# A change to a kernel

A Trainium2 kernel in raw Bass. Each change is traced through the code before it is run; then its result is given, and at the end why.

## The inputs

From the reference program:

~~~python
kernel_name = 'mk_xattn_ffn_d4_seqx_r8_6072d8'
~~~

The reference program's inputs, by name, type and shape:

~~~text
x: float32 [4, 512, 128]
ctx_1024: float32 [4, 32, 128]
mask_B_ik0: int32 [4]
mask_Bx1xSxS2_bk1: bool [4, 1, 512, 32]
L0_xattn_Wq: float32 [128, 512]
L0_xattn_Wk: float32 [128, 512]
L0_xattn_Wv: float32 [128, 512]
L0_xattn_Wo: float32 [512, 128]
L0_xattn_bo: float32 [128]
L0_ffn_gate_w: float32 [8, 128]
L0_ffn_gate_b: float32 [8]
L0_ffn_expert_bias: float32 [8]
L0_ffn_w1: float32 [8, 128, 512]
L0_ffn_b1: float32 [8, 512]
L0_ffn_w2: float32 [8, 512, 128]
L0_ffn_b2: float32 [8, 128]
L1_xattn_Wq: float32 [128, 128]
L1_xattn_Wk: float32 [128, 128]
L1_xattn_Wv: float32 [128, 128]
L1_xattn_Wo: float32 [128, 128]
L1_ffn_gate: float32 [128, 16]
L1_ffn_W1: float32 [16, 128, 256]
L1_ffn_b1: float32 [16, 256]
L1_ffn_W2: float32 [16, 256, 128]
L1_ffn_b2: float32 [16, 128]
L2_xattn_Wq: float32 [128, 128]
L2_xattn_bq: float32 [128]
L2_xattn_Wk: float32 [128, 128]
L2_xattn_bk: float32 [128]
L2_xattn_Wv: float32 [128, 128]
L2_xattn_bv: float32 [128]
L2_xattn_Wo: float32 [128, 128]
L2_xattn_bo: float32 [128]
L2_ffn_fast_b: float32 [16, 16]
L2_ffn_w_fc: float32 [512, 128]
L2_ffn_w_proj: float32 [128, 512]
L2_ffn_u: float32 [512, 16]
L2_ffn_v: float32 [16, 128]
L2_ffn_gate: float32 []
L3_xattn_Wq: float32 [128, 128]
L3_xattn_Wk: float32 [128, 128]
L3_xattn_Wv: float32 [128, 128]
L3_xattn_Wo: float32 [128, 128]
L3_ffn_signatures_raw: float32 [64, 128]
L3_ffn_knot_values: float32 [8]
L3_ffn_temperature: float32 [1]
L3_ffn_compress_w1: float32 [128, 32]
L3_ffn_compress_b1: float32 [32]
L3_ffn_compress_w2: float32 [32, 2]
L3_ffn_compress_b2: float32 [2]
L3_ffn_spline_w1: float32 [64, 2, 16]
L3_ffn_spline_b1: float32 [64, 16]
L3_ffn_spline_w2: float32 [64, 16, 1]
L3_ffn_spline_b2: float32 [64, 1]
L3_ffn_directions: float32 [64, 128]
L3_ffn_norm_gamma: float32 [128]
L3_ffn_norm_beta: float32 [128]
L3_ffn_output_scale: float32 [1]
~~~

## The kernel

This version passes the check below. Parts that the changes do not touch are left out, as marked.

~~~python
from contextlib import ExitStack
import concourse.bass as bass
from concourse import mybir
F32 = mybir.dt.float32
F32R = mybir.dt.float32r
U8 = mybir.dt.uint8
I32 = mybir.dt.int32
ALU = mybir.AluOpType
ACT = mybir.ActivationFunctionType
AX_X = mybir.AxisListType.X
P = 128
B, S, D = 4, 512, 128
W = S // P
SK = 32
# ... lines 15 to 17 left out
VC = HC * DH + HC
EPS = 1e-5
BIG = 3.0e38
MOE = {1: (8, 4), 3: (16, 2)}
TOPK = {1: 1, 3: 3}
# ... lines 23 to 26 left out
T = B * W
# ... lines 28 to 35 stand in the diff
def build(nc, A, out):
    ctx = ExitStack()
    with ctx:
        def sb(name, cols, parts=P, dt=F32):
# ... lines 40 to 45 stand in the diff
        ident = sb("ident", P)
# ... lines 47 to 66 left out
        A0 = sb("A0", B * 256)
        VW0 = sb("VW0", B * W * P)
        bo_row = {0: sb("bo0", 512, parts=1)}
        bo4 = sb("bo4", P)
# ... lines 71 to 77 stand in the diff
        wo = {l: sb(f"wo{l}", P) for l in AL}
# ... lines 79 to 85 left out
        cap6 = sb("cap6", B * W * SK)
        mask_u8 = sb("mask_u8", B * W * SK, dt=U8)
        neg3 = sb("neg3", B * W * SK)
        mx = sb("mx", 2 * H)
        e_sb = sb("e_sb", 2 * 512)
        eT = sb("eT", 2 * 512)
        p0, pT0 = e_sb[:, 0:2 * 256], eT[0:64, :]
        rs = sb("rs", 2 * H)
        on = sb("on", S)
# ... lines 95 to 99 left out
        b1 = {l: sb(f"b1_{l}", MOE[l][0] * MOE[l][1]) for l in MOE}
# ... lines 101 to 141 stand in the diff
        xs, ys = h_sb[:, 0:BODY * P], h_sb[:, BODY * P:2 * BODY * P]
        xn_all = h_sb[:, B * S:2 * B * S]
        yg = {1: [vZ[:, b * S:(b + 1) * S] for b in range(B)],
# ... lines 145 to 184 left out
        s_c0 = sem("s_c0")
# ... lines 186 to 189 left out
        s_set = sem("s_set")
# ... lines 191 to 205 left out
        s_aB = sem("s_aB")
# ... lines 207 to 226 left out
        s_gsub = sem("s_gsub")
        s_gexp = sem("s_gexp")
        s_gate = sem("s_gate")
        s_rank = sem("s_rank")
        s_sel = sem("s_sel")
        s_slot = sem("s_slot")
# ... lines 233 to 239 stand in the diff
        s_xs = [sem(f"s_xs{r}") for r in range(2)]
        s_xt = sem("s_xt")
        s_xc = sem("s_xc")
        s_wc = sem("s_wc")
        s_hh = sem("s_hh")
        s_hr = sem("s_hr")
        s_my = sem("s_my")
        s_yb = sem("s_yb")
        s_ys = [sem(f"s_ys{r}") for r in range(2)]
        s_gat = [sem(f"s_gat{b}") for b in range(B)]
# ... lines 250 to 259 left out
        def tile_of(buf, i, n=P):
            return buf[:, i * n:(i + 1) * n]
# ... lines 262 to 267 left out
        def rank_bank(l, b):
            return bank[6] if l == 1 else bank[2 + b]
# ... lines 270 to 272 left out
        tile_before = {1: 0, 3: SLOT_TILES[1]}
        gather_before = {1: 0, 3: 16 * T * TOPK[1]}
# ... lines 275 to 285 stand in the diff
        def _(sp):
            def load(s, dst, src):
                sp.dma_start(dst, src).then_inc(s, 16)
                loads[s.name] = loads.get(s.name, 0) + 16
# ... lines 290 to 299 left out
            load(s_c0, mask4[:, :], A["mask4"])
            load(s_c0, desc[:, :], A["desc"])
# ... lines 302 to 308 stand in the diff
                load(s_x[b], tile_of(x, b, S).rearrange("p (w f) -> p w f", w=W),
# ... lines 310 to 342 left out
            load(s_c7, temp[:, 0:1], rows(A["L3_ffn_temperature"]))
# ... lines 344 to 358 stand in the diff
                if l == 1:
                    load(s_wall, wall[:, 0:E * C * P].rearrange("p (e f) -> p e f", e=E), A[f"w1_{l}"].rearrange("e p f -> p e f"))
                    load(s_wall, wall[:, WHALF:WHALF + E * C * P].rearrange("p (e f) -> p e f", e=E), A[f"w2_{l}"].rearrange("e p f -> p e f"))
                    sp.wait_ge(s_pp, 8)
                else:
# ... lines 364 to 381 stand in the diff
                             tile_of(y7, b, S).rearrange("p (w f) -> p w f", w=W)).then_inc(s_out, 16)
            sp.wait_ge(s_out, 16 * B)
        @block.gpsimd
        def _(pool):
            nc.gpsimd.memset(mhalf[:, :], -0.5).then_inc(s_set, 1)
            nc.gpsimd.memset(onerow[:, :], 1.0).then_inc(s_set, 1)
            nc.gpsimd.memset(ones[:, :], 1.0).then_inc(s_res, 1)
            nc.gpsimd.memset(vZ[:, :], 0.0).then_inc(s_set, 1)
            nc.gpsimd.memset(neg3[:, :], NEG3).then_inc(s_set, 1)
# ... lines 391 to 399 stand in the diff
                if n:
# ... lines 401 to 403 left out
                pool.wait_ge(s_pw, n + 1)
# ... lines 405 to 426 stand in the diff
                                        tile_of(x, b, S).rearrange("p (w f) -> p w f", w=W),
                                        bo4[:, :].unsqueeze(1).to_broadcast([P, W, D]), ALU.add).then_inc(s_bo, 1)
# ... lines 429 to 503 left out
        def _(dve):
# ... lines 505 to 541 left out
            v.tensor_copy(ctxR[:, :].rearrange("p (b r j) -> p b r j", b=B, r=HC),
                          ctxT[:, :].rearrange("p (b j) -> p b j", b=B).unsqueeze(2).to_broadcast([P, B, HC, SK])).then_inc(s_hc, 1)
# ... lines 544 to 550 stand in the diff
                    i = v.tensor_copy(vz[64 * r:64 * r + 64, c, :, 2 * c + r, :],
# ... lines 552 to 628 left out
            def prepare7(stage):
                if stage == 1:
                    prepare7_clusters()
                    return
                dve.wait_ge(s_c7, loads["s_c7"])
                v.tensor_scalar(sgq[:, 0:NT], raw[:, :], 0.3, None, ALU.is_gt)
                v.tensor_scalar(sgq[:, NT:2 * NT], raw[:, :], -0.3, None, ALU.is_lt)
                dve.drain()
                v.tensor_tensor(sgq[:, 0:NT], sgq[:, 0:NT], sgq[:, NT:2 * NT], ALU.subtract)
                dve.drain()
                v.tensor_tensor(sgq[:, 0:NT], sgq[:, 0:NT], raw[:, :], ALU.subtract)
                dve.drain()
                sigs = rhs7[:, CL:CL + NT]
                v.tensor_tensor(sigs, raw[:, :], sgq[:, 0:NT], ALU.add)
                dve.drain()
# ... lines 644 to 677 left out
            def first_largest(one, vals, n, tiles=T):
                w_ = [P, tiles, n]
                most, largest = gred[:, 0:tiles], gred[:, tiles:2 * tiles]
                v.tensor_reduce(most, vals, AX_X, ALU.max)
                dve.drain()
                v.tensor_tensor(one, vals, most.unsqueeze(2).to_broadcast(w_), ALU.is_equal)
                dve.drain()
                v.tensor_tensor(one, one, desc[:, 16 - n:16].unsqueeze(1).to_broadcast(w_), ALU.mult)
                dve.drain()
                v.tensor_reduce(largest, one, AX_X, ALU.max)
                dve.drain()
                v.tensor_tensor(one, one, largest.unsqueeze(2).to_broadcast(w_), ALU.is_equal)
                dve.drain()
            def gating(l, b):
                E = MOE[l][0]
                w_ = [P, W, E]
                def tiles(buf):
                    return buf[:, 0:W * E].rearrange("p (w e) -> p w e", w=W)
                if l == 1:
                    dve.wait_ge(s_g, b + 1)
                    if b == 0:
                        dve.wait_ge(s_cm, loads["s_cm"])
                    v.tensor_tensor(tiles(gv), tiles(bank[1]), gb[:, :].unsqueeze(1).to_broadcast(w_), ALU.add).then_inc(s_gr, 1)
# ... lines 701 to 810 stand in the diff
# ... lines 811 to 834 left out
            normed(7, 3, tile_of(xn_all, 3, S))
            gating(1, 2)
# ... lines 837 to 842 stand in the diff
# ... lines 843 to 873 left out
            def period(l, t):
                if 0 <= t + 1 < T:
                    max_sub(l, t + 1)
                if t >= 3 and t % 2 and t < T + 3:
                    normalise(l, (t - 3) // 2)
                if l == 2 and t in (3, 7):
                    b = (t + 5) // W
                    add_experts(1, b)
                    stats_of(norm_no(2, b), b)
                if l == 4 and t in (0, 4, 8):
                    b = (t + 4) // W
                    add_experts(3, b)
                    stats_of(norm_no(4, b), b)
                if l == 6 and t == 1:
                    stats_of(norm_no(6, 3), 3)
                if t >= 8 and t % W == 0 and t < 8 + T:
                    b = t // W - 2
                    add_y(l, b)
                    stats_of(norm_no(l + 1, b), b)
            def add_experts(l, b):
# ... lines 894 to 898 left out
                else:
                    for k in range(K):
                        if k:
                            dve.drain()
                        for w in range(W):
                            t = b * W + w
                            i = v.scalar_tensor_tensor(tile_of(x, t), tile_of(yg[3][b], w * K + k), gk[:, k * T + t:k * T + t + 1],
                                                       tile_of(x, t), ALU.mult, ALU.add)
# ... lines 907 to 931 stand in the diff
# ... lines 932 to 934 left out
                dve.wait_ge(s_es, 1 if l == 1 else 2)
                for i in range(SLOT_TILES[l] // BODY):
                    body(i)
                experts = v_loads(es_late[0:1, bass.ds(SLOT_TILES[l], 2)], E)
# ... lines 939 to 942 left out
            def v_loads(src, E):
# ... lines 944 to 962 stand in the diff
# ... lines 963 to 972 left out
            period(2, 20)
            route(3, 1)
# ... lines 975 to 982 stand in the diff
# ... lines 983 to 1112 left out
        def _(act):
# ... lines 1114 to 1191 left out
            def prepare(l, stage):
                i_l = AL.index(l)
                if stage == 0:
                    if l == 2:
                        act.wait_ge(s_ca, loads["s_ca"])
                    act.wait_ge(s_k, i_l + 1)
                    if l == 4:
                        a.activation(kT[:, :], bank[0][:, 0:P], ACT.Identity, bias=bk[:, 0:1]).then_inc(s_kT, 1)
                    else:
                        a.copy(kT[:, :], bank[0][:, 0:P]).then_inc(s_kT, 1)
                else:
                    b = stage - 1
                    act.wait_ge(s_a, 4 * i_l + b + 1)
# ... lines 1205 to 1211 stand in the diff
                        act.wait_ge(s_hh, s + (tb - 1))
                    a.copy(tile_of(xsT, u % 2), bank[4 + u % 2][:, 0:P]).then_inc(s_xc, 1)
                def relu(s, u, e):
                    act.wait_ge(s_hh, s + (tb + 1))
# ... lines 1216 to 1221 left out
                def experts_of(at, count):
                    _, values = nc.values_load_multi_w_load_instructions(es_late[0:1, bass.ds(at, count)], engines=(mybir.EngineType.Activation,), min_val=0, max_val=E - 1,
                                                                         skip_runtime_bounds_check_because="a minimum on the chip bounds them")
                    return values
                def body(i):
                    experts = experts_of(i * BODY + 1, BODY)
                    for u in range(BODY):
                        s = i * BODY + u
# ... lines 1230 to 1269 stand in the diff
                    act.wait_ge(s_h5, b * 4 + (c + 1))
# ... lines 1271 to 1327 left out
        def _(pe):
# ... lines 1329 to 1381 left out
            def logits(l, b):
                E = MOE[l][0]
# ... lines 1384 to 1390 left out
            def ranks(l, b):
                E = MOE[l][0]
                out_ = rank_bank(l, b)
                pe.wait_ge(s_sel, (b + 1) if l == 1 else B + b + 1)
                if l == 1 and b:
                    pe.wait_ge(s_rk, b)
                mm(out_[:, 0:(W + 1) * E], tri[:, :], gsel[:, 0:(W + 1) * E], start=True, stop=False, skip_group_check=True)
                for t in range(W):
# ... lines 1399 to 1404 stand in the diff
            w_scores(0)
# ... lines 1406 to 1427 left out
            transposes(7, tile_of(xn_all, 3, S))
# ... lines 1429 to 1434 stand in the diff
                pe.wait_ge(s_xn, n + 1)
# ... lines 1436 to 1478 left out
            def period(l, t):
                if 0 <= t + 2 < T:
                    scores(l, t + 2)
                if t >= 6 and t % W == 2 and t < 6 + T:
                    o_turn(l, (t - 6) // W)
                if 0 <= t < T:
                    e_turn(l, t)
                if t >= 7 and t % W == 3 and t < 7 + T:
                    project(l, (t - 7) // W)
                if 0 <= t - 1 < T:
                    outputs(l, t - 1)
                if l in (2, 4) and t in (0, 4, 8):
                    turn_x(l, (t + 4) // W)
                if l == 6 and t == 3:
                    turn_x(6, 3)
                if t >= 10 and t % W == 2 and t < 10 + T:
                    turn_x(l + 1, (t - 10) // W)
                if l == 2 and t >= 12 and t % W == 0:
                    logits(3, (t - 12) // W)
            def prepare(l, stage):
# ... lines 1499 to 1510 left out
                else:
# ... lines 1512 to 1515 left out
                    elif b > 1:
                        pe.wait_ge(s_aB, 4 * i_l + b - 1)
                    mm(bank[b % 2][:, :], wq[l][:, :], kB[:, b * 512:(b + 1) * 512], start=True, stop=True).then_inc(s_a, 1)
            def prepare5(stage):
# ... lines 1520 to 1526 stand in the diff
                    i.then_inc(s_pp, 1)
                    if stage == 1:
                        mm(bank[0][0:16, 0:P], fbT[:, :], v5[:, :], start=True, stop=True).then_inc(s_pp, 1)
                else:
                    pe.wait_ge(s_pv, 12)
# ... lines 1532 to 1542 stand in the diff
                def hidden(s, u, early):
                    pe.wait_ge(s_wc, s + (tb + 1))
                    pe.wait_ge(s_xc, s + (tb + 1))
# ... lines 1546 to 1552 stand in the diff
                                                                         skip_runtime_bounds_check_because="a minimum on the chip bounds them")
                    return values
                def second(s, u, early, e):
                    pe.wait_ge(s_hr, s + (tb + 1))
# ... lines 1557 to 1562 left out
                def body(i):
                    experts = experts_of(i * BODY, BODY)
                    for u in range(BODY):
                        s = i * BODY + u
                        turn(i, s, u, s < 2)
                        if s >= 1:
# ... lines 1569 to 1576 stand in the diff
                for i in range(SLOT_TILES[l] // BODY):
                    body(i)
                hidden(last, BODY - 1, False)
                experts = experts_of(SLOT_TILES[l], 2)
# ... lines 1581 to 1593 stand in the diff
            pe.wait_ge(s_aB, 4)
# ... lines 1595 to 1605 left out
# ... lines 1606 to 1613 stand in the diff
                for c in range(4):
                    if b:
                        pe.wait_ge(s_r5, b * 4 + (c - 3))
                    mm(bank[2 + c][:, :], tile_of(wfcT, c), tile_of(xnT_all, b, S), start=True, stop=True).then_inc(s_h5, 1)
# ... lines 1618 to 1692 left out
def constants(np):
# ... lines 1694 to 1701 left out
    q, k = np.arange(P)[:, None], np.arange(SK)[None, :]
# ... lines 1703 to 1711 stand in the diff
        "mask4": (rows[:, None] // SK == np.arange(HC)[None, :]).astype(f),
        "iota": np.tile(np.arange(16, dtype=f), (P, 1)),
        "desc": np.tile(np.arange(16, 0, -1).astype(f), (P, 1)),
        "cap4": np.where(k > q, f(-BIG), f(BIG)).astype(f),
    }
def kernel(**inputs):
# ... lines 1718 to 1720 left out
    I = {k: np.asarray(v) for k, v in inputs.items()}
# ... lines 1722 to 1725 left out
    A = constants(np)
# ... lines 1727 to 1730 left out
        A[name] = lay(I[name])
# ... lines 1732 to 1745 left out
    for l, name in ((1, "L0_ffn_"), (3, "L1_ffn_")):
        E, C = MOE[l]
# ... lines 1748 to 1765 left out
~~~

## The check

Each version is built for the chip and then run in the instruction-level simulator with its race detector on. The run must end, and the outputs must be finite and agree with the reference within bounds. A version can fail by a data race, a semaphore race, a deadlock, NaN or inf, wrong values, a read of memory that it has not written, or a refusal by the build. The simulator fills memory that was never written with NaN and refuses most reads of bytes that still belong to an earlier tile. The race detector takes semaphore waits and drains, with what follows from them, as order. Queue order serves between TensorE's matmuls and transposes, except in the row-tile case below; on another engine it does not order a compute instruction's write after an earlier compute instruction's read, whatever the distance. It also counts as data races, when nothing orders them, two engines on one PSUM bank and 32-partition quadrant, reads included; two matmuls from different row tiles of one tiling mode into one bank and quadrant; and two Pool instructions in which different Q7 cores both read or both write the same 16 partitions, the cores being counted from each operand's start partition. A wait on an engine's compute instruction covers its earlier compute instructions. Most reads of SBUF or PSUM bytes last written under another tensor's name are refused, padding included.

## Change 1, to the kernel above

~~~diff
--- before.py
+++ after.py
@@ -28,8 +28,8 @@
 GT = 4
 BODY = 2 * GT
 SLOT_TILES = {l: -(-(T * TOPK[l] + MOE[l][0] - 1) // BODY) * BODY for l in MOE}
-RING = {l: 8 // MOE[l][1] for l in MOE}
-LIMIT = {l: [min(SLOT_TILES[l], (512 * TOPK[l] * (b + 1) + MOE[l][0] * (P - 1)) // P) for b in range(B)] for l in MOE}
+RING = 4
+REGION = T
 GRID = 16
 TAB = 4 * GRID + 1 + D
 COMP = 32
@@ -40,6 +40,8 @@
             return ctx.enter_context(nc.sbuf_tensor(name, [parts, cols], dt))
         def sem(name):
             return ctx.enter_context(nc.semaphore(name))
+        def tile_of_(buf, i, n):
+            return buf[:, i * n:(i + 1) * n]
         x = sb("x", B * S)
         bank = [ctx.enter_context(nc.psum_tensor(f"bank{i}", [P, 512], F32)) for i in range(8)]
         xT_ps, s_ps, e_ps, o_ps, y_ps = bank[0], bank[2:4], bank[4:6], [bank[6], bank[1]], bank[7]
@@ -71,7 +73,7 @@
         wqs = sb("wqs", 2)
         m0 = sb("m0", 32)
         r0 = sb("r0", 32)
-        AL = (2, 6, 4)
+        AL = (2, 4, 6)
         wq = {l: sb(f"wq{l}", P) for l in AL}
         wk = {l: sb(f"wk{l}", P) for l in AL}
         wv = {l: sb(f"wv{l}", P) for l in AL}
@@ -101,41 +103,37 @@
         r5 = sb("r5", 2 * S)
         s_sb = sb("s_sb", 2 * 512)
         lg3 = sb("lg3", T * 16)
-        gates = {l: sb(f"gates{l}", T * MOE[l][0]) for l in MOE}
         gv = sb("gv", W * 16)
-        gt = sb("gt", W * 16)
         gsel = sb("gsel", (W + 1) * 16)
-        choice = [sb(f"choice{k}", W * 16) for k in range(3)]
-        top = sb("top", W * 8)
+        choice = sb("choice", 3 * W * 16)
+        top = sb("top", T * 8)
         top_i = sb("top_i", W * 8, dt=mybir.dt.uint32)
         top_f = sb("top_f", W * 8)
         iota = sb("iota", 16)
         gk = sb("gk", 3 * T)
         gred = sb("gred", T * 2)
         tri = sb("tri", P)
-        before = sb("before", 16 * 16)
+        upto = sb("upto", 16 * 16)
         full = sb("full", 16)
-        number = sb("number", 64, parts=1)
-        room, last_end = sb("room", 16), sb("last_end", 16)
-        need, base1, jump = sb("need", 16), sb("base1", 16), sb("jump", 16)
+        number = sb("number", 1)
+        base0, base = sb("base0", 16), sb("base", 16)
+        count = sb("count", 16)
         ntile = sb("ntile", 16)
-        first = sb("first", 16)
         ends = sb("ends", 16)
-        none = sb("none", 16)
         cmp_ = sb("cmp_", 256)
-        rk = sb("rk", (W + 1) * 16)
-        over_ = sb("over_", W * 16)
+        reach = sb("reach", 2 * 16)
+        at_f = sb("at_f", 2)
+        of_f = sb("of_f", 2)
         slot_at = sb("slot_at", W * 16)
         slot_k = sb("slot_k", 3 * W * 16)
         slot_f = sb("slot_f", 3 * W)
         slots = sb("slots", 3 * T, dt=I32)
-        esc = A0[0:1, 0:64 * 16]
-        es_n, es_t, es_f = sb("es_n", 64, parts=1), sb("es_t", 64, parts=1), sb("es_f", 64, parts=1)
+        at_list = sb("at_list", 64, parts=1, dt=I32)
         es_late = sb("es_late", 72, parts=1, dt=I32)
         zero = sb("zero", GT * P)
         wall = sb("wall", 2 * 4096)
         WHALF = 4096
-        w1s = e_sb
+        w1s = {1: [e_sb[:, 0:512], e_sb[:, 512:1024], eT[:, 0:512], eT[:, 512:1024]], 3: [tile_of_(e_sb, i, 256) for i in range(4)]}
         xsT = on
         hT = r5
         h_sb = sb("h_sb", 2 * 4 * S)
@@ -233,7 +231,10 @@
         s_es = sem("s_es")
         s_gr = sem("s_gr")
         s_rk = sem("s_rk")
-        s_zero = sem("s_zero")
+        s_gd = sem("s_gd")
+        s_zero = {l: sem(f"s_zero{l}") for l in MOE}
+        s_tl = sem("s_tl")
+        s_tlP = sem("s_tlP")
         s_wall = sem("s_wall")
         s_b2l = sem("s_b2l")
         s_sc_x = sem("s_sc_x")
@@ -275,11 +276,10 @@
         landed = {1: 16 * W * TOPK[1], 3: 16 * W * (TOPK[1] + TOPK[3])}
         def norm_no(l, b):
             return 4 * l + b
-        NSL = max(SLOT_TILES.values())
-        xbuf = nc.dram_tensor("xbuf", (NSL * P, D), F32, kind="Internal").ap()
-        ybuf = nc.dram_tensor("ybuf", (NSL * P, D), F32, kind="Internal").ap()
-        def groups(buf):
-            return buf.rearrange("(g w p) f -> p g w f", w=GT, p=P)
+        def list_bank(l):
+            return bank[7]
+        NR = 17 * REGION
+        rowbuf = nc.dram_tensor("rowbuf", (NR * P, D), F32, kind="Internal").ap()
         loads = {}
         block = ctx.enter_context(nc.Block())
         @block.sync
@@ -302,7 +302,8 @@
             load(s_c0, iota[:, :], A["iota"])
             load(s_c0, bo_row[0][:, :], A["bo0"])
             load(s_c0, tri[:, :], A["tri"])
-            load(s_c0, before[:, :], A["before"])
+            load(s_c0, upto[:, :], A["upto"])
+            load(s_c0, base0[:, :], A["base0"])
             load(s_c0, full[:, :], A["full"])
             load(s_c0, number[:, :], A["number"])
             for b in range(B):
@@ -344,15 +345,21 @@
             load(s_c7, oscale[:, :], rows(A["L3_ffn_output_scale"]))
             load(s_c7, gamma[:, :], rows(A["L3_ffn_norm_gamma"]))
             load(s_c7, beta[:, :], rows(A["L3_ffn_norm_beta"]))
-            sp.wait_ge(s_set, 9)
-            for g in range(NSL // GT):
-                load(s_zero, groups(xbuf)[:, g], zero[:, :].rearrange("p (w f) -> p w f", w=GT))
-            def group_load(l, g, r):
-                sp.dma_start(xs[:, r * GT * P:(r + 1) * GT * P].rearrange("p (w f) -> p w f", w=GT),
-                             groups(xbuf)[:, bass.ds(g, 1)].rearrange("p g w f -> p (g w) f")).then_inc(s_xs[r], 16)
-            def group_store(l, g, r):
-                sp.dma_start(groups(ybuf)[:, bass.ds(g, 1)].rearrange("p g w f -> p (g w) f"),
-                             ys[:, r * GT * P:(r + 1) * GT * P].rearrange("p (w f) -> p w f", w=GT)).then_inc(s_ys[r], 16)
+            sp.wait_ge(s_set, 8)
+            NZ = 16 * P
+            def clear(l, i):
+                load(s_zero[l], rowbuf[i * NZ:(i + 1) * NZ].rearrange("(p a r) f -> p a (r f)", p=P, r=GT),
+                     zero[:, :].unsqueeze(1).to_broadcast([P, NZ // (P * GT), GT * P]))
+            for i in range(9):
+                clear(1, i)
+            def tiles_of(i):
+                _, values = nc.values_load_multi_w_load_instructions(at_list[0:1, bass.ds(i * BODY, BODY)], engines=(mybir.EngineType.SP,), min_val=0, max_val=NR - 1,
+                                                                     skip_runtime_bounds_check_because="minimums on the chip bound them")
+                return values
+            def tile_load(at, u):
+                sp.dma_start(tile_of(xs, u), rowbuf[bass.ds(at * P, P)]).then_inc(s_xs[u // GT], 16)
+            def tile_store(at, u):
+                sp.dma_start(rowbuf[bass.ds(at * P, P)], tile_of(ys, u)).then_inc(s_ys[u // GT], 16)
             for l in MOE:
                 E, C = MOE[l]
                 tb = tile_before[l]
@@ -364,18 +371,25 @@
                     load(s_wall, wall[:, 0:E * C * P].rearrange("p (e f) -> p e f", e=E), A[f"w1_{l}"].rearrange("e p f -> p e f"))
                     load(s_wall, wall[:, WHALF:WHALF + E * C * P].rearrange("p (e f) -> p e f", e=E), A[f"w2_{l}"].rearrange("e p f -> p e f"))
                 load(s_b2l, b2all[:, 0:E * P], rows(A["L0_ffn_b2" if l == 1 else "L1_ffn_b2"].rearrange("e f -> (e f)")))
+                if l == 1:
+                    for i in range(9, 17):
+                        clear(3, i)
+                sp.wait_ge(s_es, 1 if l == 1 else 2)
+                now = tiles_of(0)
                 sp.wait_ge(s_sc_x, gather_before[l] + 16 * T * TOPK[l])
-                for r in range(2):
-                    group_load(l, r, r)
+                for u in range(BODY):
+                    tile_load(now[u], u)
                 for i in range(1, SLOT_TILES[l] // BODY):
-                    for r in range(2):
-                        sp.wait_ge(s_xt, i * BODY + (tb - BODY + GT * (r + 1)))
-                        group_load(l, i * 2 + r, r)
-                        sp.wait_ge(s_yb, i * BODY + (tb - BODY + GT * (r + 1)))
-                        group_store(l, i * 2 + (r - 2), r)
-                for r in range(2):
-                    sp.wait_ge(s_yb, tb + SLOT_TILES[l] - BODY + GT * (r + 1))
-                    group_store(l, SLOT_TILES[l] // GT - 2 + r, r)
+                    after = tiles_of(i)
+                    for u in range(BODY):
+                        sp.wait_ge(s_xt, tb + (i - 1) * BODY + u + 1)
+                        tile_load(after[u], u)
+                        sp.wait_ge(s_yb, tb + (i - 1) * BODY + u + 1)
+                        tile_store(now[u], u)
+                    now = after
+                for u in range(BODY):
+                    sp.wait_ge(s_yb, tb + SLOT_TILES[l] - BODY + u + 1)
+                    tile_store(now[u], u)
             for b in range(B):
                 sp.wait_ge(s_o7, b + 1)
                 sp.dma_start(out[b].rearrange("(w p) f -> p w f", p=P),
@@ -391,9 +405,8 @@
             nc.gpsimd.memset(cap6[:, :], BIG).then_inc(s_set, 1)
             nc.gpsimd.memset(zero[:, :], 0.0).then_inc(s_set, 1)
             nc.gpsimd.memset(gsel[:, :], 0.0).then_inc(s_set, 1)
-            nc.gpsimd.memset(none[:, :], 0.0).then_inc(s_set, 1)
             nc.gpsimd.memset(es_late[:, :], 0).then_inc(s_set, 1)
-            pool.wait_ge(s_set, 9)
+            pool.wait_ge(s_set, 8)
             pool.wait_ge(s_res, 1)
             def power(n):
                 pool.wait_ge(s_var, n + 1)
@@ -405,22 +418,21 @@
                 nc.gpsimd.tensor_tensor(nmr[:, :], nmr[:, :], rstd[:, :], ALU.mult).then_inc(s_rstd, 1)
             def scatter(l, b, part):
                 pool.wait_ge(s_slot, (b + 1) if l == 1 else B + b + 1)
-                if l == 1 and b == 0:
-                    pool.wait_ge(s_zero, loads["s_zero"])
+                if b == 0 and part == 0:
+                    pool.wait_ge(s_zero[l], loads[s_zero[l].name])
                 for w in (2 * part, 2 * part + 1):
                     for k in range(TOPK[l]):
                         t = b * W + w
-                        nc.gpsimd.indirect_dma_start(xbuf[0:LIMIT[l][b] * P], bass.IndirectOffsetOnAxis(slots[:, k * T + t:k * T + t + 1], 0), tile_of(xn_all, t), None).then_inc(s_sc_x, 16)
+                        nc.gpsimd.indirect_dma_start(rowbuf[0:MOE[l][0] * REGION * P], bass.IndirectOffsetOnAxis(slots[:, k * T + t:k * T + t + 1], 0), tile_of(xn_all, t), None).then_inc(s_sc_x, 16)
             def gather(l, b, part):
                 K = TOPK[l]
-                groups_needed = SLOT_TILES[l] // GT
-                if part == 0:
+                if b == 0 and part == 0:
                     for r in range(2):
-                        pool.wait_ge(s_ys[r], 16 * (tile_before[l] // BODY + (groups_needed + 1 - r) // 2))
+                        pool.wait_ge(s_ys[r], 16 * GT * (tile_before[l] + SLOT_TILES[l]) // BODY)
                 for w in (2 * part, 2 * part + 1):
                     for k in range(K):
                         c = k * T + b * W + w
-                        nc.gpsimd.indirect_dma_start(tile_of(yg[l][b], w * K + k), None, ybuf[0:LIMIT[l][b] * P], bass.IndirectOffsetOnAxis(slots[:, c:c + 1], 0)).then_inc(s_gat[b], 16)
+                        nc.gpsimd.indirect_dma_start(tile_of(yg[l][b], w * K + k), None, rowbuf[0:MOE[l][0] * REGION * P], bass.IndirectOffsetOnAxis(slots[:, c:c + 1], 0)).then_inc(s_gat[b], 16)
             def add_bo(b):
                 pool.wait_ge(s_xn, norm_no(4, b) + 1)
                 nc.gpsimd.tensor_tensor(tile_of(x, b, S).rearrange("p (w f) -> p w f", w=W),
@@ -544,7 +556,7 @@
             dve.wait_ge(s_pp, 1)
             v.tensor_copy(kT0[:, :], bank[0][:, :]).then_inc(s_pv, 1)
             dve.wait_ge(s_pp, 2)
-            dve.wait_ge(s_set, 9)
+            dve.wait_ge(s_set, 8)
             vz = vZ[:, :].rearrange("p (c t h j) -> p c t h j", c=4, t=B * W, h=H0)
             for c in range(4):
                 for r in range(2):
@@ -701,110 +713,87 @@
                     dve.drain()
                     v.tensor_tensor(tiles(gv), tiles(gv), eb[:, :].unsqueeze(1).to_broadcast(w_), ALU.add)
                     dve.drain()
-                    first_largest(tiles(choice[0]), tiles(gv), E, W)
-                    v.tensor_copy(tiles(gsel), tiles(choice[0])).then_inc(s_sel, 1)
+                    first_largest(tiles(choice), tiles(gv), E, W)
+                    v.tensor_copy(tiles(gsel), tiles(choice)).then_inc(s_sel, 1)
                     return
-                logit = lg3[:, b * W * E:(b + 1) * W * E].rearrange("p (w e) -> p w e", w=W)
-                most, total = gred[:, 0:W], gred[:, W:2 * W]
                 dve.wait_ge(s_lg, b + 1)
-                v.tensor_reduce(most, logit, AX_X, ALU.max)
-                dve.drain()
-                v.tensor_tensor(tiles(gv), logit, most.unsqueeze(2).to_broadcast(w_), ALU.subtract).then_inc(s_gsub, 1)
-                dve.wait_ge(s_gexp, b + 1)
-                v.tensor_reduce(total, tiles(gv), AX_X, ALU.add)
-                dve.drain()
-                v.reciprocal(total, total)
-                dve.drain()
-                v.tensor_tensor(tiles(gv), tiles(gv), total.unsqueeze(2).to_broadcast(w_), ALU.mult)
-                dve.drain()
-                for w in range(W):
-                    v.max(top[:, w * 8:(w + 1) * 8], gv[:, w * E:(w + 1) * E])
-                dve.drain()
-                for w in range(W):
-                    v.max_index(top_i[:, w * 8:(w + 1) * 8], top[:, w * 8:(w + 1) * 8], gv[:, w * E:(w + 1) * E])
-                tops = top[:, :].rearrange("p (w k) -> p w k", w=W)
-                v.tensor_reduce(total, tops[:, :, 0:3], AX_X, ALU.add)
+                for w in range(W):
+                    t = b * W + w
+                    v.max(tile_of(top, t, 8), tile_of(lg3, t, E))
+                dve.drain()
+                for w in range(W):
+                    t = b * W + w
+                    v.max_index(tile_of(top_i, w, 8), tile_of(top, t, 8), tile_of(lg3, t, E))
                 dve.drain()
                 v.tensor_copy(top_f[:, :], top_i[:, :])
-                v.tensor_scalar(total, total, 1e-12, None, ALU.max)
-                dve.drain()
-                of = top_f[:, :].rearrange("p (w k) -> p w k", w=W)
+                dve.drain()
+                ranked = top_f[:, :].rearrange("p (w k) -> p k w", w=W)[:, 0:3]
+                chosen = choice[:, :].rearrange("p (k w e) -> p k w e", k=3, w=W)
                 for k in range(3):
-                    v.tensor_tensor(tiles(choice[k]), iota[:, :].unsqueeze(1).to_broadcast(w_), of[:, :, k:k + 1].to_broadcast(w_), ALU.is_equal)
-                v.reciprocal(total, total)
-                dve.drain()
-                v.tensor_tensor(tiles(gsel), tiles(choice[0]), tiles(choice[1]), ALU.add)
-                v.tensor_tensor(gk[:, :].rearrange("p (k t) -> p t k", k=3)[:, b * W:(b + 1) * W], tops[:, :, 0:3],
-                                total.unsqueeze(2).to_broadcast([P, W, 3]), ALU.mult)
-                dve.drain()
-                v.tensor_tensor(tiles(gsel), tiles(gsel), tiles(choice[2]), ALU.add).then_inc(s_sel, 1)
+                    v.tensor_tensor(chosen[:, k], iota[:, :].unsqueeze(1).to_broadcast(w_), ranked[:, k].unsqueeze(2).to_broadcast(w_), ALU.is_equal)
+                dve.drain()
+                v.tensor_reduce(gsel[:, 0:W * E], choice[:, :].rearrange("p (k n) -> p n k", k=3), AX_X, ALU.add).then_inc(s_sel, 1)
             def route(l, b):
                 E = MOE[l][0]
-                K, NS, n = TOPK[l], SLOT_TILES[l], W * E
+                K, n = TOPK[l], W * E
+                if b == 0:
+                    v.tensor_copy(base[:, 0:E], base0[:, 0:E])
+                    dve.drain()
                 dve.wait_ge(s_rank, (b + 1) if l == 1 else B + b + 1)
-                v.tensor_copy(rk[:, 0:n + E], rank_bank(l, b)[:, 0:n + E]).then_inc(s_rk, 1)
-                if b == 0:
-                    v.tensor_copy(room[:, 0:E], none[:, 0:E])
-                    v.tensor_copy(last_end[:, 0:E], none[:, 0:E])
-                    v.tensor_copy(es_f[:, :], none[0:1, 0:1].to_broadcast([1, 64]))
-                dve.drain()
-                rank = rk[:, 0:n].rearrange("p (w e) -> p w e", w=W)
-                total = rk[:, n:n + E]
-                def wide(a):
-                    return a[:, 0:E].unsqueeze(1).to_broadcast([P, W, E])
-                over = over_[:, 0:n].rearrange("p (w e) -> p w e", w=W)
-                at = slot_at[:, 0:n].rearrange("p (w e) -> p w e", w=W)
-                v.tensor_tensor(need[:, 0:E], total, room[:, 0:E], ALU.subtract)
-                v.scalar_tensor_tensor(base1[:, 0:E], last_end[:, 0:E], -1.0, room[:, 0:E], ALU.add, ALU.subtract)
-                v.tensor_tensor(over, rank, wide(room), ALU.is_gt)
-                dve.drain()
-                past = cmp_[:, 0:E * 4].rearrange("p (e m) -> p e m", e=E)
-                v.tensor_tensor(past, need[:, 0:E].unsqueeze(2).to_broadcast([P, E, 4]), full[:, 0:4].unsqueeze(1).to_broadcast([P, E, 4]), ALU.is_gt)
-                v.tensor_tensor(at, rank, wide(base1), ALU.add)
-                dve.drain()
-                v.tensor_reduce(ntile[:, 0:E], past, AX_X, ALU.add)
-                dve.drain()
-                earlier = cmp_[:, 0:E * E].rearrange("p (e f) -> p e f", e=E)
-                v.tensor_tensor(earlier, ntile[:, 0:E].unsqueeze(1).to_broadcast([P, E, E]),
-                                before[:, :].rearrange("p (e f) -> p e f", e=16)[:, 0:E, 0:E], ALU.mult)
-                dve.drain()
-                v.tensor_reduce(first[:, 0:E], earlier, AX_X, ALU.add)
-                v.scalar_tensor_tensor(room[:, 0:E], ntile[:, 0:E], float(P), need[:, 0:E], ALU.mult, ALU.subtract)
-                dve.drain()
-                if b:
-                    v.tensor_scalar(first[:, 0:E], first[:, 0:E], ends[:, E - 1:E], None, ALU.add)
-                    dve.drain()
-                v.scalar_tensor_tensor(jump[:, 0:E], first[:, 0:E], float(P), last_end[:, 0:E], ALU.mult, ALU.subtract)
-                v.tensor_tensor(ends[:, 0:E], first[:, 0:E], ntile[:, 0:E], ALU.add)
-                dve.drain()
-                v.tensor_tensor(over, over, wide(jump), ALU.mult)
-                v.scalar_tensor_tensor(need[:, 0:E], ends[:, 0:E], float(P), last_end[:, 0:E], ALU.mult, ALU.subtract)
-                dve.drain()
-                v.tensor_tensor(at, at, over, ALU.add)
-                v.scalar_tensor_tensor(need[:, 0:E], ntile[:, 0:E], 0.0, need[:, 0:E], ALU.is_gt, ALU.mult)
-                dve.drain()
-                for k in range(K):
-                    v.tensor_tensor(slot_k[:, k * n:(k + 1) * n], slot_at[:, 0:n], choice[k][:, 0:n], ALU.mult)
-                v.tensor_tensor(last_end[:, 0:E], last_end[:, 0:E], need[:, 0:E], ALU.add)
+                placed = rank_bank(l, b)
+                v.tensor_tensor(slot_at[:, 0:n].rearrange("p (w e) -> p w e", w=W), placed[:, 0:n].rearrange("p (w e) -> p w e", w=W),
+                                base[:, 0:E].unsqueeze(1).to_broadcast([P, W, E]), ALU.add)
+                dve.drain()
+                v.tensor_tensor(slot_k[:, 0:K * n].rearrange("p (k n) -> p k n", k=K), choice[:, 0:K * n].rearrange("p (k n) -> p k n", k=K),
+                                slot_at[:, 0:n].unsqueeze(1).to_broadcast([P, K, n]), ALU.mult)
+                v.tensor_tensor(base[:, 0:E], base[:, 0:E], placed[:, n:n + E], ALU.add).then_inc(s_rk, 1)
                 dve.drain()
                 v.tensor_reduce(slot_f[:, 0:K * W], slot_k[:, 0:K * n].rearrange("p (t e) -> p t e", e=E), AX_X, ALU.add)
                 dve.drain()
                 v.tensor_copy(slots[:, :].rearrange("p (k t) -> p k t", k=3)[:, 0:K, b * W:(b + 1) * W],
                               slot_f[:, 0:K * W].rearrange("p (k w) -> p k w", k=K)).then_inc(s_slot, 1)
-                reached = esc[:, 0:NS * E].rearrange("p (s e) -> p s e", e=E)
-                v.tensor_tensor(reached, number[:, 0:NS].unsqueeze(2).to_broadcast([1, NS, E]), ends[0:1, 0:E].unsqueeze(1).to_broadcast([1, NS, E]), ALU.is_ge)
-                dve.drain()
-                v.tensor_reduce(es_n[:, 0:NS], reached, AX_X, ALU.add)
-                dve.drain()
-                v.tensor_scalar(es_t[:, 0:NS], es_n[:, 0:NS], float(E), -float(E), ALU.is_ge, ALU.mult)
-                v.tensor_tensor(es_f[:, 0:NS], es_f[:, 0:NS], es_n[:, 0:NS], ALU.add)
-                dve.drain()
-                v.tensor_tensor(es_f[:, 0:NS], es_f[:, 0:NS], es_t[:, 0:NS], ALU.add)
-                dve.drain()
-                if b == B - 1:
-                    v.tensor_scalar(es_f[:, 0:NS], es_f[:, 0:NS], float(E - 1), None, ALU.min)
-                    dve.drain()
-                    v.tensor_copy(es_late[:, 2:NS + 2], es_f[:, 0:NS]).then_inc(s_es, 1)
+            def slot_list(l):
+                E, NS = MOE[l][0], SLOT_TILES[l]
+                many = cmp_[0:NS, 0:E * 16].rearrange("p (e m) -> p e m", e=E)
+                summed = cmp_[0:NS, 0:E * E].rearrange("p (e f) -> p e f", e=E)
+                v.tensor_tensor(count[0:NS, 0:E], base[0:NS, 0:E], base0[0:NS, 0:E], ALU.subtract)
+                dve.drain()
+                v.tensor_tensor(many, count[0:NS, 0:E].unsqueeze(2).to_broadcast([NS, E, 16]), full[0:NS, :].unsqueeze(1).to_broadcast([NS, E, 16]), ALU.is_gt)
+                dve.drain()
+                v.tensor_reduce(ntile[0:NS, 0:E], many, AX_X, ALU.add)
+                dve.drain()
+                v.tensor_tensor(summed, ntile[0:NS, 0:E].unsqueeze(1).to_broadcast([NS, E, E]),
+                                upto[:, :].rearrange("p (e f) -> p e f", e=16)[0:NS, 0:E, 0:E], ALU.mult)
+                dve.drain()
+                v.tensor_reduce(ends[0:NS, 0:E], summed, AX_X, ALU.add)
+                dve.drain()
+                v.tensor_scalar(reach[0:NS, 0:E], ends[0:NS, 0:E], number[0:NS, 0:1], None, ALU.is_le)
+                dve.drain()
+                v.tensor_tensor(reach[0:NS, E:2 * E], reach[0:NS, 0:E], ntile[0:NS, 0:E], ALU.mult)
+                dve.drain()
+                v.tensor_reduce(at_f[0:NS, 0:2], reach[0:NS, 0:2 * E].rearrange("p (i e) -> p i e", i=2), AX_X, ALU.add)
+                dve.drain()
+                v.tensor_scalar(of_f[0:NS, 0:1], at_f[0:NS, 0:1], float(E - 1), None, ALU.min)
+                v.tensor_scalar(at_f[0:NS, 1:2], at_f[0:NS, 1:2], -1.0, number[0:NS, 0:1], ALU.mult, ALU.add)
+                dve.drain()
+                v.scalar_tensor_tensor(of_f[0:NS, 1:2], at_f[0:NS, 0:1], float(REGION), at_f[0:NS, 1:2], ALU.mult, ALU.add).then_inc(s_tl, 1)
+                dve.wait_ge(s_tlP, 1 if l == 1 else 2)
+                v.tensor_copy(es_late[:, 2:NS + 2], list_bank(l)[0:1, 0:NS])
+                v.tensor_copy(at_list[:, 0:NS], list_bank(l)[0:1, 64:64 + NS]).then_inc(s_es, 1)
+            def gate_weights(stage):
+                tops = top[:, :].rearrange("p (t k) -> p t k", k=8)[:, :, 0:3]
+                gk_ = gk[:, :].rearrange("p (k t) -> p t k", k=3)
+                if stage == 0:
+                    v.tensor_tensor(gk_, tops, tops[:, :, 0:1].to_broadcast([P, T, 3]), ALU.subtract).then_inc(s_gsub, 1)
+                    return
+                dve.wait_ge(s_gexp, 1)
+                v.tensor_reduce(gred[:, 0:T], gk_, AX_X, ALU.add)
+                dve.drain()
+                v.tensor_scalar(gred[:, 0:T], gred[:, 0:T], 1e-12, None, ALU.max)
+                dve.drain()
+                v.reciprocal(gred[:, 0:T], gred[:, 0:T])
+                dve.drain()
+                v.tensor_tensor(gk_, gk_, gred[:, 0:T].unsqueeze(2).to_broadcast([P, T, 3]), ALU.mult)
             for b in range(1, B):
                 dve.wait_ge(s_x[b], 16)
             norm(1, 1)
@@ -837,6 +826,7 @@
             route(1, 2)
             gating(1, 3)
             route(1, 3)
+            slot_list(1)
             def max_sub(l, t):
                 g = att_before[l] * W + t
                 s = s_ps[t % 2][:, :].rearrange("p (h j) -> p h j", h=H)
@@ -907,25 +897,30 @@
                 i.then_inc(s_gad, 1)
             def moe(l):
                 E, C = MOE[l]
-                tb, R, n = tile_before[l], RING[l], MOE[l][1] * P
+                tb, n = tile_before[l], MOE[l][1] * P
                 def add_bias(s, u, e):
                     dve.wait_ge(s_my, s + (tb + 1))
                     v.tensor_tensor(tile_of(ys, u), bank[6 + u % 2][:, 0:P], b2all[:, bass.ds(e * P, P)], ALU.add).then_inc(s_yb, 1)
+                def weight(s, e):
+                    if s >= RING:
+                        dve.wait_ge(s_hh, s + (tb + 1 - RING))
+                    v.tensor_copy(w1s[l][s % RING], wall[:, bass.ds(e * n, n)]).then_inc(s_wc, 1)
                 def body(i):
-                    experts = v_loads(es_late[0:1, bass.ds(i * BODY, BODY + 2)], E)
+                    experts = v_loads(es_late[0:1, bass.ds(i * BODY, BODY + 4)], E)
+                    if i == 0:
+                        weight(0, experts[2])
+                        weight(1, experts[3])
                     for u in range(BODY):
                         s = i * BODY + u
-                        if s >= R:
-                            dve.wait_ge(s_hh, s + (tb + 1 - R))
-                        v.tensor_copy(w1s[:, (u % R) * n:(u % R + 1) * n], wall[:, bass.ds(experts[u + 2] * n, n)]).then_inc(s_wc, 1)
+                        if s + 2 < SLOT_TILES[l]:
+                            weight(s + 2, experts[u + 4])
                         if s >= 2:
-                            if (u - 2) % GT == 0 and i:
-                                dve.wait_ge(s_ys[(u - 2) // GT], i * 16 + 16 * (tb // BODY))
+                            if (u - 2) % GT == 0 and s >= BODY + 2:
+                                dve.wait_ge(s_ys[(u - 2) % BODY // GT], 16 * GT * (tb // BODY + (s - 2) // BODY))
                             add_bias(s - 2, (u - 2) % BODY, experts[u])
                         if u % 2:
                             dve.drain()
-                        if l == 1:
-                            beside(s)
+                        beside(l, s)
                 if l == 1:
                     dve.wait_ge(s_wall, 32)
                     dve.wait_ge(s_b2l, 16)
@@ -944,19 +939,15 @@
                 _, values = nc.values_load_multi_w_load_instructions(src, engines=(mybir.EngineType.DVE,), min_val=0, max_val=E - 1,
                                                                         skip_runtime_bounds_check_because="a minimum on the chip bounds them")
                 return values
-            def beside(s):
-                if s == 3:
-                    prepare(6, 0)
-                if s in (4, 5, 6, 7):
-                    prepare(6, s - 3)
-                if s == 8:
-                    prepare(6, 5)
-                if s in (9, 10, 13, 14, 17, 19):
-                    prepare5((9, 10, 13, 14, 17, 19).index(s))
-                if s in (18, 20):
-                    prepare7((s - 18) // 2)
-                if s == 22:
-                    v.copy_predicated(cap6[:, :], mask_u8[:, :], neg3[:, :])
+            def beside(l, s):
+                if l == 1:
+                    if s in (3, 5, 9, 12, 16, 19):
+                        prepare5((3, 5, 9, 12, 16, 19).index(s))
+                    if s in (20, 22):
+                        prepare7((s - 20) // 2)
+                else:
+                    if s in (4, 12):
+                        gate_weights((s - 4) // 8)
             for stage in range(6):
                 prepare(2, stage)
             moe(1)
@@ -975,8 +966,11 @@
             for b in (2, 3):
                 gating(3, b)
                 route(3, b)
-            for stage in range(6):
-                prepare(4, stage)
+            slot_list(3)
+            for l in (4, 6):
+                for stage in range(6):
+                    prepare(l, stage)
+            v.copy_predicated(cap6[:, :], mask_u8[:, :], neg3[:, :])
             moe(3)
             def squares(b):
                 for c in range(4):
@@ -1205,7 +1199,7 @@
                     a.copy(aB[l][:, b * 512:(b + 1) * 512], bank[b % 2][:, :]).then_inc(s_aB, 1)
             def moe(l):
                 E, C = MOE[l]
-                tb, R = tile_before[l], RING[l]
+                tb = tile_before[l]
                 def rows(s, u, early):
                     act.wait_ge(s_xt, s + (tb + 1))
                     if not early or tb:
@@ -1230,40 +1224,26 @@
                         rows(s, u, s < 2)
                         if s >= 1:
                             relu(s - 1, (u - 1) % BODY, experts[u])
-                        if l == 1:
-                            beside(s)
+                        if l == 3 and s == 6:
+                            gate_exp()
                 act.wait_ge(s_es, 1 if l == 1 else 2)
                 for i in range(SLOT_TILES[l] // BODY):
                     body(i)
                 relu(SLOT_TILES[l] - 1, BODY - 1, experts_of(SLOT_TILES[l] + 1, 1)[0])
                 normed(l + 1, 0)
                 turned(l + 1, 0)
-            def beside(s):
-                if s == 2:
-                    prepare(6, 0)
-                if s in (6, 8, 10, 12):
-                    prepare(6, s // 2 - 2)
+            def gate_exp():
+                act.wait_ge(s_gsub, 1)
+                a.activation(gk[:, :], gk[:, :], ACT.Exp).then_inc(s_gexp, 1)
             act.wait_ge(s_cm, loads["s_cm"])
             for stage in range(5):
                 prepare(2, stage)
             moe(1)
-            def gate_exp(b):
-                act.wait_ge(s_gsub, b + 1)
-                a.activation(gv[:, :], gv[:, :], ACT.Exp).then_inc(s_gexp, 1)
-            for t in range(-1, 14):
+            for t in range(-1, 26):
                 period(2, t)
-            gate_exp(0)
-            for t in range(14, 18):
-                period(2, t)
-            gate_exp(1)
-            for t in range(18, 22):
-                period(2, t)
-            gate_exp(2)
-            for t in range(22, 26):
-                period(2, t)
-            gate_exp(3)
-            for stage in range(5):
-                prepare(4, stage)
+            for l in (4, 6):
+                for stage in range(5):
+                    prepare(l, stage)
             moe(3)
             def relu5(b):
                 for c in range(4):
@@ -1399,6 +1379,12 @@
                     i = mm(out_[:, (t + 1) * E:(W + 1) * E].rearrange("p (n e) -> p n e", e=E), ones[:, :],
                            gsel[:, t * E:(t + 1) * E].unsqueeze(1).to_broadcast([P, W - t, E]), start=False, stop=(t == W - 1), skip_group_check=True)
                 i.then_inc(s_rank, 1)
+            def slot_list(l):
+                NS = SLOT_TILES[l]
+                pe.wait_ge(s_tl, 1 if l == 1 else 2)
+                for i in range(2):
+                    m = mm(list_bank(l)[0:1, i * 64:i * 64 + NS], of_f[0:NS, i:i + 1], ident[0:NS, 0:NS], start=True, stop=True)
+                m.then_inc(s_tlP, 1)
             pe.wait_ge(s_pv, 8)
             transposes(0)
             transposes(1)
@@ -1429,6 +1415,7 @@
             ranks(1, 2)
             logits(1, 3)
             ranks(1, 3)
+            slot_list(1)
             def turn_x(l, b):
                 n = norm_no(l, b)
                 src = {3: tile_of(xn_all, b, S), 7: tile_of(xn7, b, S)}.get(l, xn)
@@ -1520,7 +1507,7 @@
                 if stage < 2:
                     if stage == 0:
                         pe.wait_ge(s_c5, loads["s_c5"])
-                        pe.wait_ge(s_aB, 8)
+                        pe.wait_ge(s_aB, 4)
                     pe.wait_ge(s_pv, 9 + stage)
                     for c in range(4):
                         i = nc.tensor.transpose(tile_of(bank[stage], c), tile_of(ab, c), ident[:, :])
@@ -1532,11 +1519,11 @@
                     mm(bank[1][:, :], t1[:, :], u5T[:, :], start=True, stop=True).then_inc(s_pp, 1)
             def moe(l):
                 E, C = MOE[l]
-                tb, R = tile_before[l], RING[l]
+                tb = tile_before[l]
                 n = C * P
                 def turn(i, s, u, early):
                     if u % GT == 0:
-                        pe.wait_ge(s_xs[u // GT], i * 16 + (16 * (tb // BODY) + 16))
+                        pe.wait_ge(s_xs[u // GT], 16 * GT * (i + tb // BODY + 1))
                     if not early or tb:
                         pe.wait_ge(s_xc, s + (tb - 1))
                     nc.tensor.transpose(bank[4 + u % 2][:, 0:P], tile_of(xs, u), ident[:, :]).then_inc(s_xt, 1)
@@ -1546,7 +1533,7 @@
                     if not early or tb:
                         pe.wait_ge(s_hr, s + (tb - 1))
                     for c in range(C):
-                        h = mm(tile_of(bank[2 + u % 2], c), w1s[:, (u % R) * n + c * P:(u % R) * n + (c + 1) * P], tile_of(xsT, u % 2), start=True, stop=True)
+                        h = mm(tile_of(bank[2 + u % 2], c), tile_of(w1s[l][s % RING], c), tile_of(xsT, u % 2), start=True, stop=True)
                     h.then_inc(s_hh, 1)
                 def experts_of(at, count):
                     _, values = nc.values_load_multi_w_load_instructions(es_late[0:1, bass.ds(at, count)], engines=(mybir.EngineType.PE,), min_val=0, max_val=E - 1,
@@ -1569,8 +1556,8 @@
                             hidden(s - 1, (u - 1) % BODY, s < 3)
                         if s >= 2:
                             second(s - 2, (u - 2) % BODY, s < 4, experts[u])
-                        if l == 1:
-                            beside(s)
+                        if l == 1 and s in (7, 14, 18):
+                            prepare5((7, 14, 18).index(s))
                 last = SLOT_TILES[l] - 1
                 pe.wait_ge(s_es, 1 if l == 1 else 2)
                 pe.wait_ge(s_wall, 32 if l == 1 else 64)
@@ -1581,13 +1568,6 @@
                 second(last - 1, BODY - 2, False, experts[0])
                 second(last, BODY - 1, False, experts[1])
                 turn_x(l + 1, 0)
-            def beside(s):
-                if s == 2:
-                    prepare(6, 0)
-                if s in (6, 8, 10, 12):
-                    prepare(6, s // 2 - 2)
-                if s in (12, 16, 18):
-                    prepare5((12, 16, 18).index(s))
             for stage in range(5):
                 prepare(2, stage)
             moe(1)
@@ -1606,8 +1586,10 @@
             for t in range(22, 25):
                 period(2, t)
             ranks(3, 3)
-            for stage in range(5):
-                prepare(4, stage)
+            slot_list(3)
+            for l in (4, 6):
+                for stage in range(5):
+                    prepare(l, stage)
             moe(3)
             def hidden5(b):
                 pe.wait_ge(s_xnT, norm_no(5, b) + 1)
@@ -1703,9 +1685,10 @@
     e = np.arange(16)
     return {
         "tri": (rows[:, None] <= rows[None, :]).astype(f),
-        "before": np.tile((e[None, :] < e[:, None]).astype(f).reshape(1, 256), (P, 1)),
+        "upto": np.tile((e[None, :] <= e[:, None]).astype(f).reshape(1, 256), (P, 1)),
+        "base0": np.tile(e.astype(f) * (REGION * P) - 1, (P, 1)),
         "full": np.tile(np.arange(16, dtype=f) * P, (P, 1)),
-        "number": np.arange(64, dtype=f)[None],
+        "number": np.arange(P, dtype=f)[:, None],
         "ident": np.eye(P, dtype=f),
         "peT": np.ascontiguousarray(pe.T),
         "mask16": (rows[:, None] // DH == np.arange(H)[None, :]).astype(f),
~~~

### Trace

1. The hunks in order:
- Constants: RING becomes 4, REGION=16, and LIMIT goes.
- `tile_of_` is added, and AL becomes (2,4,6).
- SBUF names: `choice` is merged; `upto`, `base0`, `base`, `count`, `reach`, `at_f`, `of_f` and `at_list` are new; `none`, `gates`, `esc` and others go. `w1s` spreads over `e_sb` and `eT`.
- Semaphores: s_gd, s_zero per layer, s_tl, s_tlP. DRAM: one `rowbuf` of 272 tiles.
- SP: clears, tile lists, and loads and stores per tile. Pool: s_set 8, new ranges and waits.
- DVE: gating, route, `slot_list`, `gate_weights`, moe, beside. ACT: `gate_exp` moves into moe(3). PE: `slot_list` in bank[7], s_aB 8 to 4, prepare(6) after prepare(4). Host constants follow.

2. s_set. The memsets are mhalf, onerow, vZ, neg3, cap6, zero, gsel, es_late: 8 (`ones` counts on s_res). The three printed waits say 8, so they agree.

3. Clears. NZ=2048 rows; destination [128,4,512], source [128,512] broadcast to the same. Layer 1 clears regions 0..8, layer 3 clears 9..16; `loads` gives 144 and 128. SP is traced before Pool, so both keys exist.

4. Do slots stay in bounds? Layer 1: 24 slots, at least 16 real tiles, spare s-total at most 7, so tile 8*16+7=135, inside region 8 (128..143). Layer 3: 64 slots, at least 48 real, spare at most 15, tile 271=NR-1. One expert gets at most 2048 rows, which is 16 tiles and fills its region exactly.

5. Route. `base0`=2048e-1 plus the inclusive rank gives zero-based rows. The last block of `placed` is the total on every partition, because the extra gsel block stays zero. `base` is read, drained, updated, drained. Each instruction has one PSUM input. s_rk sits on the second read and covers the first.

6. `slot_list`, layer 1 with counts such as 300, 0, 129: ntile 3,0,2, ends 3,3,5. Slot 3: reached = experts 0 and 1, at_f=(2,3), offset -3+3=0, tile 2*16+0=32. Right. Sizes: E*16 is at most 256 in cmp_, 2E=32 in reach. Every dependent pair has a drain. `number` is now [P,1], legal as a pointer scalar.

7. Transposing the list: of_f [NS,1] against ident [NS,NS] gives [1,NS] at columns 0 and 64 of bank[7]. Can the second `start=True` harm the first? The Trainium skill's PSUM page says first_mm clears bits, not data, and neither product accumulates later. Values to 271 need nine bits. DVE reads after s_tlP; PE's next printed use of bank[7], `second`, follows s_es. Earlier y_ps results appear to be consumed by DVE's add_y, before s_tl.

8. es_late: written to NS+2=66; DVE body 7 reads 56..67, and 66, 67 hold the memset zero. Layer 1 body 2 reads 16..27, also defined. at_list is rewritten for layer 3 after SP's layer 1 reads: those precede the last stores, s_ys, gathers, s_gat, DVE.

9. SP loop, layer 1. Body 0 loads 8 tiles; s_xs[0] and s_xs[1] reach 64. For i=1, u=0: s_xt 1, load, s_yb 1, store. PE slot 8 needs s_xs[0]=128, which needs s_yb only to 3. PE slot 12 needs the load of u=7, so s_yb 7: `add_bias(6)` at DVE slot 8, done. No cycle. Body 2 repeats this eight higher; the tail stores slots 16..23.

10. DVE overwriting ys: s=10 waits s_ys[0] at 64*(0+1); s=14 waits s_ys[1]=64; s=18 and 22 wait 128. Layer 3, s=10: 64*(3+1)=256, after 192 from layer 1. Gather waits: 64*24//8=192 and 64*88//8=704, the exact totals. Later stores of a half need later s_yb values, so no early increment can fill a count.

11. Weights: slot s'>=4 waits s_hh = s'+tb-3, so hidden(s'-4) is done. PE hidden(s-1) needs weight(s-1), written in DVE iteration s-3. Could `eT` still be in use? Layer 0's PE reads precede ranks and s_tlP; layer 2's refill of eT follows PE transposes queued after moe(1).

12. rowbuf used for input and output: a store follows its load through s_xs, transpose, s_yb. Distinct slots have distinct tiles. Layer 3's scatters follow the layer 1 gathers: DVE runs add_experts(1,3) at period(2,7), before route(3,0) signals s_slot. Layer 1 gathers in turn waited for all the stores. clear(3) touches tiles from 144 up, above 135.

13. Gates: top values minus the first, exp on ACT at slot 6, normalisation at DVE slot 12. DVE slot 4 needs only PE slot 4, so ACT's wait is met. The sum is at least 1, so 1e-12 is idle; the weights equal the old softmax ratio. top holds 16*8 columns, gk 48.

14. prepare5: DVE 3,5 | PE 7 | DVE 9,12 | PE 14 | DVE 16 | PE 18 | DVE 19, the old alternation. Stage 0 follows prepare(2) alone, four s_aB, so 4 covers ACT's reads of banks 0 and 1.

15. prepare(6) now directly follows prepare(4). PE's b=3 waits s_aB only through b=1, so ACT may still read bank[0] (b=2) when stage 0 of 6 writes it. Formerly slots lay between. kT and kB are safe: PE stage 4 waited for DVE's kB, and s_k gates ACT. Whether stage 0 waits on s_aB stands in lines 1499 to 1510, left out; the 4*i_l forms suggest counting across layers. This stays open.

16. Removed gate_exp waits carried ACT progress to DVE before ranks(3,b) writes banks 2 to 5. DVE reads s_ps itself, and PE's `outputs` presumably waits for the evacuated eT. s_lg still orders the logits. Some of the placement is left out.

17. SP holds 16 tile values at once (`now` and `after`); nothing printed limits that.

18. The printed counts, ranges and waits agree. The riskiest new access is a store into `rowbuf`, which shares its buffer with loads; `sp.wait_ge(s_yb, tb + (i - 1) * BODY + u + 1)` closes it. The remaining risk is a bank[0] race at prepare(6), resting on unseen lines. The forecast is a pass.

Verdict before the run: it passes the check (chance of passing: 66 in 100).

### Result

The version passed the check.

## Why change 1 passed

A near version failed with a data race:

~~~text
RaceCondition: Single-core race (core 0)
WRITE(ybuf) without proper synchronization with prior op WRITE(ybuf) that updates s_ys1 to 144, but this WRITE only waited on s_ys1 >= 128. Both are SDMA packets (numbered per (queue, engine) ring, over the whole run, in the order their producers registered them): prior is packets on HWDGE queue of SP (qSPDynamicHW) engines 0,1,2,3,4,5,6,7,8,9,10,11,12,13,14,15 (#125 on engine 0); current is packets on HWDGE queue of SP (qSPDynamicHW) engines 0,1,2,3,4,5,6,7,8,9,10,11,12,13,14,15 (#126 on engine 0): same ring (engine 0), but no packet from #125 up to (not including) #126 carries DMB or WB, and [cut]
[cut]
~~~

From that version to this one (the hunks that bear on the fault; 3 others are left out):

~~~diff
--- before.py
+++ after.py
@@ -279,7 +279,6 @@
         def list_bank(l):
             return bank[7]
-        NR = 16 * REGION
-        xbuf = nc.dram_tensor("xbuf", (NR * P, D), F32, kind="Internal").ap()
-        ybuf = nc.dram_tensor("ybuf", (NR * P, D), F32, kind="Internal").ap()
+        NR = 17 * REGION
+        rowbuf = nc.dram_tensor("rowbuf", (NR * P, D), F32, kind="Internal").ap()
         loads = {}
         block = ctx.enter_context(nc.Block())
@@ -350,7 +349,7 @@
             NZ = 16 * P
             def clear(l, i):
-                load(s_zero[l], xbuf[i * NZ:(i + 1) * NZ].rearrange("(p a r) f -> p a (r f)", p=P, r=GT),
+                load(s_zero[l], rowbuf[i * NZ:(i + 1) * NZ].rearrange("(p a r) f -> p a (r f)", p=P, r=GT),
                      zero[:, :].unsqueeze(1).to_broadcast([P, NZ // (P * GT), GT * P]))
-            for i in range(8):
+            for i in range(9):
                 clear(1, i)
             def tiles_of(i):
@@ -359,7 +358,7 @@
                 return values
             def tile_load(at, u):
-                sp.dma_start(tile_of(xs, u), xbuf[bass.ds(at * P, P)]).then_inc(s_xs[u // GT], 16)
+                sp.dma_start(tile_of(xs, u), rowbuf[bass.ds(at * P, P)]).then_inc(s_xs[u // GT], 16)
             def tile_store(at, u):
-                sp.dma_start(ybuf[bass.ds(at * P, P)], tile_of(ys, u)).then_inc(s_ys[u // GT], 16)
+                sp.dma_start(rowbuf[bass.ds(at * P, P)], tile_of(ys, u)).then_inc(s_ys[u // GT], 16)
             for l in MOE:
                 E, C = MOE[l]
@@ -776,9 +775,7 @@
                 dve.drain()
                 v.tensor_scalar(of_f[0:NS, 0:1], at_f[0:NS, 0:1], float(E - 1), None, ALU.min)
-                v.tensor_scalar(of_f[0:NS, 1:2], at_f[0:NS, 1:2], -1.0, number[0:NS, 0:1], ALU.mult, ALU.add)
-                dve.drain()
-                v.tensor_scalar(of_f[0:NS, 1:2], of_f[0:NS, 1:2], float(REGION - 1), None, ALU.min)
-                dve.drain()
-                v.scalar_tensor_tensor(of_f[0:NS, 1:2], of_f[0:NS, 0:1], float(REGION), of_f[0:NS, 1:2], ALU.mult, ALU.add).then_inc(s_tl, 1)
+                v.tensor_scalar(at_f[0:NS, 1:2], at_f[0:NS, 1:2], -1.0, number[0:NS, 0:1], ALU.mult, ALU.add)
+                dve.drain()
+                v.scalar_tensor_tensor(of_f[0:NS, 1:2], at_f[0:NS, 0:1], float(REGION), at_f[0:NS, 1:2], ALU.mult, ALU.add).then_inc(s_tl, 1)
                 dve.wait_ge(s_tlP, 1 if l == 1 else 2)
                 v.tensor_copy(es_late[:, 2:NS + 2], list_bank(l)[0:1, 0:NS])
~~~

The easiest place to break was the spare slots, those past the last real tile. For them `at_f[0:NS, 0:1]` is E. The tile now comes from that unclamped value: `v.scalar_tensor_tensor(of_f[0:NS, 1:2], at_f[0:NS, 0:1], float(REGION), at_f[0:NS, 1:2], ALU.mult, ALU.add)`. Spares therefore start at tile 128 in layer 1 and 256 in layer 3, and no expert uses their region in that layer. With at most 8 or 16 spares they end at 135 and 271, and `NR = 17 * REGION` holds them.

The near version multiplied `of_f[0:NS, 0:1]`, already clamped to E-1. Spare j then got tile (E-1)*16+j, which is also real tile j of the last expert whenever that expert has more than j tiles.

The message reports two `ybuf` writes with `s_ys1` going to 144. Two earlier bodies give 128 and slot 20's store gives 144. The next packet, #126, is likely slot 21's store. That fits a last expert whose only tile sits in slot 20, followed by spare 0, both on tile 112. SP's tail waits only on `s_yb` between them.

The deciding rule is in the Trainium skill's DMA page and in the message: two DMAs on one ring are not ordered in their writes without a completion wait. The code supplies distinct tiles instead.

On a chip. No chip run of this version is shown, and a pass in the simulator leaves that open.

The trace in hindsight. The forecast was right. Step 4 decided it, placing spares at 8*16+7=135 and at 271, and step 12 used it: "Distinct slots have distinct tiles". That is exactly the property the near version lacked, though step 18 named the load and store sharing of `rowbuf` as the riskiest access. Recounted: s_ys totals 192 and 704, clears 144 and 128, and `clear(3, i)` from tile 144 up all hold. Steps 15 and 16 rested on left-out lines or a guess, as did "appear to be consumed" in step 7. The pass settles the bank[0] doubt at prepare(6) and the dropped gate_exp waits for the checker, without showing which unseen line closes them. It also settles step 17's doubt about 16 tile values on SP for the build.

To carry over. When tiles are addressed through a computed list with padding slots, compute the address of the first and last padding slot and compare it with every real one. A clamp that is harmless for choosing weights can make two unordered DMA stores hit the same DRAM rows.
